# A change to a kernel

A Trainium2 kernel in raw Bass. Each change is traced through the code before it is run; then its result is given, and at the end why.

## The inputs

From the reference program:

~~~python
kernel_name = 'mk_vit_tower_postln_d1_tok_img1024_r4_b4d672'
~~~

The reference program's inputs, by name, type and shape:

~~~text
x: float32 [128, 3, 84, 84]
L0_tok_pixel_masks: float32 [4, 1, 168, 168]
L0_tok_conv_w: float32 [256, 3, 14, 14]
L0_tok_class_emb: float32 [256]
L0_tok_la_ln_q_g: float32 [256]
L0_tok_la_ln_q_b: float32 [256]
L0_tok_la_wq: float32 [256, 256]
L0_tok_la_ln_kv_g: float32 [256]
L0_tok_la_ln_kv_b: float32 [256]
L0_tok_la_wkv: float32 [256, 512]
L0_tok_la_proj_w: float32 [256, 256]
L0_tok_la_proj_b: float32 [256]
L0_tok_ga_ln_q_g: float32 [256]
L0_tok_ga_ln_q_b: float32 [256]
L0_tok_ga_wq: float32 [256, 256]
L0_tok_ga_ln_kv_g: float32 [256]
L0_tok_ga_ln_kv_b: float32 [256]
L0_tok_ga_wkv: float32 [256, 512]
L0_tok_ga_proj_w: float32 [256, 256]
L0_tok_ga_proj_b: float32 [256]
L0_tok_mod_w: float32 [256, 256]
L0_tok_mod_b: float32 [256]
L0_attn_Wq: float32 [256, 256]
L0_attn_bq: float32 [256]
L0_attn_Wk: float32 [256, 256]
L0_attn_bk: float32 [256]
L0_attn_Wv: float32 [256, 256]
L0_attn_bv: float32 [256]
L0_attn_rel_emb: float32 [16, 1023]
L0_ffn_W1: float32 [8, 256, 1024]
L0_ffn_b1: float32 [8, 1024]
L0_ffn_W2: float32 [8, 1024, 256]
L0_ffn_b2: float32 [8, 256]
L0_ffn_Wg: float32 [256, 8]
L0_ffn_bg: float32 [8]
~~~

## The kernel

This version passes the check below. Parts that the changes do not touch are left out, as marked.

~~~python
from contextlib import ExitStack
import concourse.bass as bass
from concourse import mybir
ALU = mybir.AluOpType
ACT = mybir.ActivationFunctionType
F32 = mybir.dt.float32
F32R = mybir.dt.float32r
U32 = mybir.dt.uint32
AX_X = mybir.AxisListType.X
EPS = 1e-5
def build(nc, x, conv_w, class_emb, q_g, q_b, wq, kv_g, kv_b, wkv, proj_w, proj_b, gq_g, gq_b, gwq,
          gkv_g, gkv_b, gwkv, gproj_w, gproj_b, mod_w, mod_b, aWq, abq, aWk, abk, aWv, abv, rel,
          W1, b1, W2, b2, Wg, bg, out):
    B, CIN, IMG, _ = x.shape
    C = conv_w.shape[0]
    PS = conv_w.shape[2]
    P = 128
    KC = C // P
    GRID = IMG // PS
    CS = 3
    NW = (GRID // CS) ** 2
    NP = CS * CS
# ... lines 23 to 25 left out
    T = NW + 1
    H16 = rel.shape[0]
    DK = C // H16
    E, _, HID = W1.shape
    J = HID // P
# ... lines 31 to 33 left out
    K = CL * PS
# ... lines 35 to 48 left out
    BANKS = -(-T // 2)
    with ExitStack() as ctx:
        def sb(name, shape, dt=F32):
            return ctx.enter_context(nc.sbuf_tensor(name, shape, dt))
        def sem(name):
            return ctx.enter_context(nc.semaphore(name))
        psum = ctx.enter_context(nc.psum_tensor("psum", [P, 8, 512], F32))
        PATCH_BANK = (0, 1, 2)
        CONV_BANK = (3, 4)
        TURN_BANK = 5
        RESULT_BANK = (6, 7)
        XT_BANK = (4, 5, 6)
        HIDDEN_BANK = (0, 2)
        EXPERT_BANK = 4
        GATE_BANK = 7
        ident = sb("ident", [P, P])
        minus_half = sb("minus_half", [P, 16])
# ... lines 66 to 72 stand in the diff
        b1_cols = cols[:, 0:E * J].rearrange("p (e j) -> p e j", e=E)
        kvg_cols = cols[:, E * J:E * J + KC]
        kvb_cols = cols[:, E * J + KC:E * J + 2 * KC]
        row = {name: sb("row_" + name, [P, width]) for name, width in (
            ("q_g", C), ("q_b", C), ("proj_b", C), ("gkv_g", C), ("gkv_b", C), ("gproj_b", C), ("mod_b", C),
            ("class", C), ("qkv_b", 3 * C), ("bg", E))}
# ... lines 79 to 98 left out
        def sbt(name, shape, dt=F32):
            return tokenizer_memory.enter_context(nc.sbuf_tensor(name, shape, dt))
# ... lines 101 to 134 left out
        def sbs(name, shape, dt=F32):
            return start_memory.enter_context(nc.sbuf_tensor(name, shape, dt))
# ... lines 137 to 140 left out
        row["gq_g"] = sbs("row_gq_g", [P, C])
        row["gq_b"] = sbs("row_gq_b", [P, C])
# ... lines 143 to 148 left out
        w1_raw = sb("w1_raw", [P, KC, HID])
        w2_raw = sb("w2_raw", [P, J, C])
# ... lines 151 to 160 left out
        xt_f = sb("xt_f", [P, KC, TOK])
        xt_hi = sb("xt_hi", [P, KC, TOK], F32R)
        xt_lo = sb("xt_lo", [P, KC, TOK], F32R)
        g8 = sb("g8", [P, 6, T, E])
# ... lines 165 to 171 stand in the diff
        h_lo = sb("h_lo", [P, 2, TOK], F32R)
        fin = sb("fin", [P, T, C])
        first_loaded = sem("first_loaded")
        early_loaded = sem("early_loaded")
        wkv_loaded = sem("wkv_loaded")
        late_loaded = sem("late_loaded")
        lines_loaded = [sem(f"lines_loaded_{r}") for r in range(CS)]
        w1_loaded = sem("w1_loaded")
        w2_loaded = sem("w2_loaded")
        stored = sem("stored")
        ident_made = sem("ident_made")
        consts_made = sem("consts_made")
# ... lines 184 to 213 left out
        shifted = sem("shifted")
        exp_done = sem("exp_done")
# ... lines 216 to 230 left out
        xt_turned = sem("xt_turned")
        xt_split = sem("xt_split")
        gate_scored = sem("gate_scored")
# ... lines 234 to 239 stand in the diff
        w_lo_done = sem("w_lo_done")
        hidden_done = sem("hidden_done")
        relu_done = sem("relu_done")
        h_hi_done = sem("h_hi_done")
        h_split = sem("h_split")
        hidden_used = sem("hidden_used")
        acc_ready = sem("acc_ready")
# ... lines 247 to 256 left out
        def extras(s):
            found = [(kind, w) for w in range(NW) for kind, at in
                     (("query", QUERY), ("proj", PROJ), ("mod", MOD), ("gkv", GKV), ("qkv", QKV))
                     if s == NP * w + at]
# ... lines 261 to 280 left out
        def copied(kind, w, part=0):
            return result_order.index((kind, w, part)) + 1
        def slot_of(t):
            w, n = divmod(t, NP)
            return n // CS, ((w % 2) * CS + n % CS) * PS
        VAR_ORDER = [found for s in range(STEPS) for found in
                     [("class", 0)] * (s == CLASSQ - 1)
# ... lines 288 to 294 stand in the diff
        def pair_products(eng, w, own, a, b):
            if own:
                return eng.tensor_tensor(prod[:, 0:w + 1, :], akv[:, T - 1 - w:T, 0:C],
                                         aq[:, w, :].unsqueeze(1).broadcast_to([P, w + 1, C]), ALU.mult)
            return eng.tensor_tensor(prod[:, w + 1 + a:w + 1 + b, :], aq[:, a:b, :],
                                     akv[:, T - 1 - w, 0:C].unsqueeze(1).broadcast_to([P, b - a, C]), ALU.mult)
        def weigh_tokens(eng, i):
            return eng.tensor_tensor(att_prod[:, i].rearrange("p j (h d) -> p j h d", h=H16),
                                     akv[:, :, C:2 * C].rearrange("p j (h d) -> p j h d", h=H16),
                                     att_s[:, 1, i].rearrange("p h j -> p j h").unsqueeze(3).broadcast_to(
                                         [P, T, H16, DK]), ALU.mult)
        block = ctx.enter_context(nc.Block())
        @block.sync
        def _(sp):
            rows_of = x.rearrange("b c (r k) x -> r b c (k x)", k=PS)
            def load_lines(hy, r):
                sp.dma_start(lines[:, r].rearrange("p (c k) x -> p c (k x)", c=CIN),
                             rows_of[hy * CS + r]).then_inc(lines_loaded[r], 16)
            def load(dst, src, which):
                sp.dma_start(dst, src).then_inc(which, 16)
            load(conv_raw[:], conv_w.rearrange("(h o) c y x -> o h (c y x)", o=P), first_loaded)
            load(rows_in[0:E * J], b1.rearrange("e (j p) -> (e j) p", p=P), early_loaded)
            load(rows_in[E * J:E * J + KC], kv_g.rearrange("(k p) -> k p", p=P), early_loaded)
            load(rows_in[E * J + KC:E * J + 2 * KC], kv_b.rearrange("(k p) -> k p", p=P), early_loaded)
            load_lines(0, 0)
            load(wkv_raw[:], wkv.rearrange("(k p) n -> p k n", p=P), wkv_loaded)
            load_lines(0, 1)
            load_lines(0, 2)
            for name, src in (("class", class_emb), ("gq_g", gq_g), ("gq_b", gq_b), ("q_g", q_g), ("q_b", q_b),
                              ("proj_b", proj_b), ("gkv_g", gkv_g), ("gkv_b", gkv_b), ("gproj_b", gproj_b),
                              ("mod_b", mod_b), ("bg", bg)):
                load(row[name][:], src.partition_broadcast(P), late_loaded)
            for dst, src in ((gwq_sb[:], gwq), (wq_sb[:], wq), (proj_sb[:], proj_w), (gwkv_sb[:], gwkv),
                             (mod_sb[:], mod_w), (gproj_sb[:], gproj_w), (qkv_w[:, :, 0:C], aWq),
                             (qkv_w[:, :, C:2 * C], aWk), (qkv_w[:, :, 2 * C:3 * C], aWv), (wg_sb[:], Wg)):
                load(dst, src.rearrange("(k p) n -> p k n", p=P), late_loaded)
# ... lines 331 to 352 stand in the diff
            sp.wait_ge(stored, 16 * T)
        def piece(j):
            if j < J // 2:
                k, h = divmod(j, J // 2 // KC)
                wide = HID * KC // (J // 2)
                cut = slice(h * wide, (h + 1) * wide)
                return w1_raw[:, k, cut], lambda u: w1_hi[u][:, k, cut], lambda u: w1_lo[u][:, k, cut]
            a = (j - J // 2) * 2
            return w2_raw[:, a:a + 2, :], lambda u: w2_hi[u][:, a:a + 2, :], lambda u: w2_lo[u][:, a:a + 2, :]
        @block.scalar
        def _(act):
            act.wait_ge(cols_turned, 1)
            nc.scalar.activation(cols[:], psum[:, RESULT_BANK[0], 0:E * J + 2 * KC], ACT.Copy).then_inc(cols_copied, 1)
            act.wait_ge(conv_mean_made, 1)
            for k in range(NK):
                nc.scalar.activation(conv_hi[0:K, k, 0:C], psum[0:K, k, 0:C], ACT.Identity,
                                     bias=conv_mean[0:K, 1, k:k + 1]).then_inc(conv_hi_done, 1)
            def patch_highs(t):
                if t >= 2:
                    act.wait_ge(conv_done, t - 1)
                for g, (a, b) in enumerate(GROUPS):
                    act.wait_ge(patch_turned, 2 * t + g + 1)
                    nc.scalar.activation(patch_hi[0:K, t % 2, a:b, :],
                                         psum[0:K, PATCH_BANK[(2 * t + g) % 3], 0:(b - a) * P],
                                         ACT.Copy).then_inc(patch_hi_done, 1)
            def copy_centred(t):
                act.wait_ge(conv_done, t + 1)
                if t >= CEN_RING:
                    act.wait_ge(turned, turn_order.index(("kv", t - CEN_RING)) + 1)
                    act.wait_ge(sumsq_done, t - CEN_RING + 1)
                    act.wait_ge(red_summed, t - CEN_RING + 1)
                nc.scalar.activation(cen[:, t % CEN_RING, :], psum[:, CONV_BANK[t % 2], 0:CW], ACT.Copy).then_inc(cen_copied, 1)
            def copy_turned(item):
# ... lines 386 to 391 left out
                nc.scalar.activation(dst, psum[:, TURN_BANK, 0:C], ACT.Copy).then_inc(turn_copied, 1)
# ... lines 393 to 417 left out
            for s in range(STEPS):
                if s < NT:
                    patch_highs(s)
                if s == 0:
                    act.wait_ge(kv_bias_made, 1)
                    nc.scalar.activation(kv_bias[:], psum[:, RESULT_BANK[1], :], ACT.Copy).then_inc(kv_bias_copied, 1)
# ... lines 424 to 435 left out
                for w in range(NW):
                    if s == NP * w + SCORE + 2:
                        act.wait_ge(shifted, w + 1)
                        nc.scalar.activation(score[:, 2], score[:, 1], ACT.Exp).then_inc(exp_done, 1)
                if SPLIT0 <= s < SPLIT0 + J:
                    j = s - SPLIT0
                    act.wait_ge(w1_loaded if j < J // 2 else w2_loaded, 16)
                    raw, hi, _ = piece(j)
                    nc.scalar.activation(hi(0), raw, ACT.Copy).then_inc(w_hi_done, 1)
                if s == GATT:
                    act.wait_ge(shifted, NW + 1)
                    nc.scalar.activation(gscore[:, 2], gscore[:, 1], ACT.Exp).then_inc(exp_done, 1)
            act.wait_ge(shifted, NW + 2)
            nc.scalar.activation(att_s[:, 2], att_s[:, 1], ACT.Exp).then_inc(exp_done, 1)
            for n, i in enumerate(XT_ORDER):
                act.wait_ge(xt_turned, n + 1)
                src = psum[:, XT_BANK[n % 3], 0:C].rearrange("p (k t) -> p k t", k=KC)
                nc.scalar.activation(xt_hi[:, :, i * P:(i + 1) * P], src, ACT.Copy)
                nc.scalar.activation(xt_f[:, :, i * P:(i + 1) * P], src, ACT.Copy).then_inc(xt_copied, 1)
            act.wait_ge(shifted, NW + 3)
# ... lines 456 to 486 stand in the diff
            pe.wait_ge(first_loaded, 16)
            for k in range(NK):
                for h in range(KC):
                    last = nc.tensor.transpose(psum[0:K, k, h * P:(h + 1) * P],
                                               conv_raw[:, h, START[k] * PS:START[k] * PS + K], ident[:])
            last.then_inc(conv_w_turned, 1)
            pe.wait_ge(early_loaded, 16 * 3)
            n = E * J + 2 * KC
            nc.tensor.transpose(psum[:, RESULT_BANK[0], 0:n], rows_in[:], ident[0:n, 0:n]).then_inc(cols_turned, 1)
            def kv_bias_product():
                pe.wait_ge(kvb_widened, 1)
                pe.wait_ge(wkv_loaded, 16)
                for k in range(KC):
                    last = nc.tensor.matmul(psum[:, RESULT_BANK[1], :], kvb_wide[:, k, :], wkv_raw[:, k, :],
                                            start=(k == 0), stop=(k == KC - 1))
                last.then_inc(kv_bias_made, 1)
            def turn_patches(t):
                pe.wait_ge(patches_gathered, t + 1)
                for g, (a, b) in enumerate(GROUPS):
# ... lines 506 to 510 left out
                    for k in range(a, b):
                        last = nc.tensor.transpose(psum[0:K, bank, (k - a) * P:(k - a + 1) * P],
                                                   patches[:, t % 3, START[k] * PS:START[k] * PS + K], ident[:])
                    last.then_inc(patch_turned, 1)
            def convolve(t):
# ... lines 516 to 525 left out
                for m, (p, w) in enumerate(passes):
                    last = nc.tensor.matmul(dst, p, w, start=(m == 0), stop=(m == len(passes) - 1))
                last.then_inc(conv_done, 1)
            def turn(item):
# ... lines 530 to 559 left out
                for k in range(KC):
                    last = nc.tensor.transpose(psum[:, TURN_BANK, k * P:(k + 1) * P],
                                               src[:, k * P:(k + 1) * P], ident[:])
                last.then_inc(turned, 1)
            def project(kind, w, part):
# ... lines 565 to 591 left out
                for m, (p, m_w) in enumerate(passes):
                    last = nc.tensor.matmul(psum[:, bank, 0:width], p, m_w, start=(m == 0),
                                            stop=(m == len(passes) - 1))
                last.then_inc(projected, 1)
            for s in range(STEPS):
# ... lines 597 to 600 left out
                if s == CLASSQ:
                    pe.wait_ge(late_loaded, 16 * LATE)
# ... lines 603 to 614 left out
            for n, i in enumerate(PE_SUMS):
                if i in POOL_QUERIES:
                    pe.wait_ge(pool_valued, POOL_QUERIES.index(i) + 1)
                else:
                    pe.wait_ge(dve_valued, DVE_QUERIES.index(i) + 1)
                pe.wait_ge(token_done, T)
                nc.tensor.matmul(psum[:, n, 0:C], ident[:], hs[:, i, :], start=True, stop=False)
                for j in range(T):
                    last = nc.tensor.matmul(psum[:, n, 0:C], ident[:], att_prod[:, i, j, :], start=False,
                                            stop=(j == T - 1))
                last.then_inc(values_summed, 1)
            for n, i in enumerate(XT_ORDER):
# ... lines 627 to 630 left out
                for k in range(KC):
                    last = nc.tensor.transpose(psum[:, XT_BANK[n % 3], k * P:(k + 1) * P],
                                               h1[:, i, k * P:(k + 1) * P], ident[:])
                last.then_inc(xt_turned, 1)
            pe.wait_ge(xt_copied, T)
            for i in range(T):
                for k in range(KC):
                    last = nc.tensor.matmul(psum[:, GATE_BANK, i * E:(i + 1) * E],
                                            xt_f[:, k, i * P:(i + 1) * P], wg_sb[:, k, :],
# ... lines 640 to 648 stand in the diff
                          ((w1_hi[u][:, k, cut], xt_hi[:, k, :]), (w1_hi[u][:, k, cut], xt_lo[:, k, :]),
                           (w1_lo[u][:, k, cut], xt_hi[:, k, :]))]
                for m, (w, xt) in enumerate(passes):
                    for a in range(2):
# ... lines 653 to 665 stand in the diff
                              (h_lo[:, j % 2, cut], w2_hi[u][:, j, :]))
                    for m, (h, w) in enumerate(passes):
# ... lines 668 to 715 stand in the diff
            def link(ins):
                chain[0] += 1
                ins.then_inc(pool_chain, 1)
                pool.wait_ge(pool_chain, chain[0])
            link(nc.gpsimd.memset(ident[:], 0.0))
# ... lines 721 to 726 stand in the diff
            def power(dst, src, done):
                nc.gpsimd.tensor_tensor(dst, src, minus_half[:, 0:src.shape[1]], ALU.pow).then_inc(done, 1)
            def sum_reduced(t):
# ... lines 730 to 737 left out
            def gather_patches(t):
# ... lines 739 to 744 left out
                nc.gpsimd.tensor_scalar(patches[:, t % 3, :].rearrange("p (l x) -> p l x", x=PS),
                                        lines[:, r, :, col:col + PS], 1.0, 0.0, ALU.mult, ALU.add
# ... lines 747 to 749 left out
            for k in range(KC):
                last = nc.gpsimd.tensor_copy(kvb_wide[:, k, :], kvb_cols[:, k:k + 1].broadcast_to([P, P]))
            last.then_inc(kvb_widened, 1)
            for s in range(STEPS):
# ... lines 754 to 757 left out
                for w in range(NW):
                    at = s - NP * w
                    if at == RED:
                        pool.wait_ge(var_done, VAR_ORDER.index(("red", w)) + 1)
# ... lines 762 to 766 left out
                        if w == 0:
                            pool.wait_ge(late_loaded, 16 * LATE)
# ... lines 769 to 787 left out
                    if at == LOCAL:
                        pool.wait_ge(var_done, VAR_ORDER.index(("local", w)) + 1)
# ... lines 790 to 798 left out
                if s == CLASSQ - 1:
                    pool.wait_ge(var_done, VAR_ORDER.index(("class", 0)) + 1)
                    power(rs[:, NW:T], ve[:, NW:T], rstd_done)
                if SPLIT0 <= s < SPLIT0 + J:
                    j = s - SPLIT0
                    raw, hi, lo = piece(j)
                    pool.wait_ge(w_hi_done, j + 1)
                    nc.gpsimd.tensor_tensor(lo(0), raw, hi(0).bitcast(F32), ALU.subtract).then_inc(w_lo_done, 1)
            pool.wait_ge(probs_done, NW + 2)
            for i in POOL_QUERIES:
                weigh_tokens(nc.gpsimd, i).then_inc(pool_valued, 1)
            pool.wait_ge(var_done, VAR_ORDER.index("attention") + 1)
            power(rs[:, 1:T], ve[:, 1:T], rstd_done)
# ... lines 812 to 817 stand in the diff
            pool.wait_ge(var_done, VAR_ORDER.index("output") + 1)
            power(rs[:], ve[:], rstd_done)
        @block.vector
        def _(dve):
            chain = [0]
            def link(ins):
                chain[0] += 1
                return ins.then_inc(dve_chain, 1)
            def settle():
                dve.wait_ge(dve_chain, chain[0])
            V = nc.vector
            dve.wait_ge(conv_w_turned, 1)
            link(V.tensor_reduce(conv_mean[0:K, 0, :], psum[0:K, 0:NK, 0:C], AX_X, ALU.add))
            settle()
            V.tensor_scalar(conv_mean[0:K, 1, :], conv_mean[0:K, 0, :], -1.0 / C, None, ALU.mult
                            ).then_inc(conv_mean_made, 1)
            link(V.tensor_scalar(conv_mean[0:K, 0, :], conv_mean[0:K, 0, :], 1.0 / C, None, ALU.mult))
            dve.wait_ge(conv_mean_made, 1)
            settle()
            mean_twice = conv_mean[0:K, 0, :].unsqueeze(2).broadcast_to([K, NK, 2])
            link(V.tensor_copy(conv_hi[0:K, :, C:CW], mean_twice))
            settle()
            link(V.tensor_tensor(conv_lo[0:K, :, C:CW], mean_twice, conv_hi[0:K, :, C:CW].bitcast(F32), ALU.subtract))
            for k in range(NK):
                dve.wait_ge(conv_hi_done, k + 1)
                V.scalar_tensor_tensor(out=conv_lo[0:K, k, 0:C], in0=psum[0:K, k, 0:C],
                                       scalar=conv_mean[0:K, 1, k:k + 1], in1=conv_hi[0:K, k, 0:C].bitcast(F32),
                                       op0=ALU.add, op1=ALU.subtract).then_inc(conv_w_centred, 1)
# ... lines 846 to 849 left out
            def split_wkv():
# ... lines 851 to 855 left out
                for k in range(KC):
                    last = V.scalar_tensor_tensor(out=wkv_lo[:, k, :], in0=wkv_raw[:, k, :], scalar=kvg_cols[:, k:k + 1],
                                                  in1=wkv_hi[:, k, :].bitcast(F32), op0=ALU.mult, op1=ALU.subtract)
                last.then_inc(wkv_split, 1)
            def patch_lows(t):
                for g, (a, b) in enumerate(GROUPS):
                    dve.wait_ge(patch_hi_done, 2 * t + g + 1)
                    V.tensor_tensor(patch_lo[0:K, t % 2, a:b, :],
                                    psum[0:K, PATCH_BANK[(2 * t + g) % 3], 0:(b - a) * P].rearrange(
                                        "p (k t) -> p k t", t=P),
                                    patch_hi[0:K, t % 2, a:b, :].bitcast(F32), ALU.subtract).then_inc(patch_lo_done, 1)
            def turn_low(t):
                dve.wait_ge(turn_copied, turn_order.index(("kv", t)) + 1)
                V.tensor_tensor(turn_lo[:, t % 2, :], psum[:, TURN_BANK, 0:C], turn_hi[:, t % 2, :].bitcast(F32),
                                ALU.subtract).then_inc(turn_lo_done, 1)
# ... lines 871 to 890 left out
            def reduced_query(w):
                dve.wait_ge(rstd_done, VAR_ORDER.index(("red", w)) + 1)
# ... lines 893 to 896 left out
                V.tensor_tensor(redln[:], work[:], row["q_b"][:], ALU.add).then_inc(redln_done, 1)
# ... lines 898 to 908 left out
            def softmax_shift(w):
# ... lines 910 to 917 left out
                V.tensor_tensor(score[:, 1], score[:, 0], stat8[:, 0, :].unsqueeze(1).broadcast_to([P, NP, H8]),
                                ALU.subtract).then_inc(shifted, 1)
            def softmax_weights(w):
                dve.wait_ge(exp_done, w + 1)
# ... lines 922 to 928 left out
                V.tensor_tensor(probe[:, 1], probe[:, 0], rstd[:, w, 0:NP].unsqueeze(2).broadcast_to([P, NP, H8]),
                                ALU.mult).then_inc(probs_done, 1)
# ... lines 931 to 935 left out
            def sum_values(w, part):
                cut = slice(part * C // 2, (part + 1) * C // 2)
# ... lines 938 to 948 left out
            def score_pairs(w):
                dve.wait_ge(qkv_done, w + 1)
                first = max(0, w - POOL_PAIRS)
# ... lines 952 to 964 left out
            for s in range(STEPS):
# ... lines 966 to 973 left out
                if s == CLASSQ - 1:
                    dve.wait_ge(late_loaded, 16 * LATE)
                    layer_norm_stats(row["class"][:], NW)
                if s == CLASSQ:
                    dve.wait_ge(rstd_done, VAR_ORDER.index(("class", 0)) + 1)
                    layer_norm(class_ln[:], row["class"][:], NW, row["gq_g"][:], row["gq_b"][:], class_ln_done)
                for w in range(NW):
                    at = s - NP * w
                    if at == RED:
# ... lines 983 to 988 left out
                        V.tensor_scalar(var_eps[:, w, NP:NP + 1], sumsq[:, w, NP:NP + 1], 1.0 / (C * NP * NP), EPS,
                                        ALU.mult, ALU.add).then_inc(var_done, 1)
# ... lines 991 to 1020 left out
                    if at == LOCAL + 1:
                        dve.wait_ge(rstd_done, VAR_ORDER.index(("local", w)) + 1)
                        layer_norm(kvln[:], local[:, w % 2, :], w, row["gkv_g"][:], row["gkv_b"][:], kvln_done)
                    if at == TOKEN:
                        dve.wait_ge(result_copied, copied("mod", w))
                        V.tensor_tensor(hs[:, w, :], res[:, 1, :], row["mod_b"][:], ALU.add).then_inc(token_done, 1)
# ... lines 1027 to 1034 left out
                if s == GATT:
# ... lines 1036 to 1038 left out
                    V.tensor_tensor(gscore[:, 1], gscore[:, 0], gstat[:, 0, :].unsqueeze(1).broadcast_to([P, NW, H8]),
                                    ALU.subtract).then_inc(shifted, 1)
                    dve.wait_ge(exp_done, NW + 1)
# ... lines 1042 to 1045 left out
                    V.tensor_tensor(gprob[:], gscore[:, 2], gstat[:, 2, :].unsqueeze(1).broadcast_to([P, NW, H8]),
                                    ALU.mult).then_inc(probs_done, 1)
# ... lines 1048 to 1053 left out
                if s == CLASSO + 2:
# ... lines 1055 to 1057 left out
                    V.tensor_tensor(hs[:, NW, :], work[:], row["class"][:], ALU.add).then_inc(token_done, 1)
# ... lines 1059 to 1072 left out
            V.tensor_tensor(att_s[:, 1], att_s[:, 0], att_m[:, 0].unsqueeze(3).broadcast_to(over_keys),
                            ALU.subtract).then_inc(shifted, 1)
            dve.wait_ge(exp_done, NW + 2)
# ... lines 1076 to 1079 left out
            V.tensor_tensor(att_s[:, 1], att_s[:, 2], att_m[:, 2].unsqueeze(3).broadcast_to(over_keys),
                            ALU.mult).then_inc(probs_done, 1)
# ... lines 1082 to 1084 left out
            for n, i in enumerate(DVE_SUMS):
                dve.wait_ge(dve_valued, DVE_QUERIES.index(i) + 1)
# ... lines 1087 to 1093 left out
            def stats(i):
                if i in PE_SUMS:
                    dve.wait_ge(values_summed, PE_SUMS.index(i) + 1)
# ... lines 1097 to 1106 left out
            dve.wait_ge(rstd_done, VAR_ORDER.index("attention") + 1)
            for n, i in enumerate(XT_ORDER):
                if i == 0:
                    dve.wait_ge(rstd_done, VAR_ORDER.index("attention_last") + 1)
                V.tensor_scalar(h1[:, i, :], attended(i), mv[:, i, 0:1], rs[:, i:i + 1], ALU.subtract, ALU.mult
                                ).then_inc(h1_done, 1)
            for n, i in enumerate(XT_ORDER):
                dve.wait_ge(xt_copied, n + 1)
                V.tensor_tensor(xt_lo[:, :, i * P:(i + 1) * P],
                                psum[:, XT_BANK[n % 3], 0:C].rearrange("p (k t) -> p k t", k=KC),
                                xt_hi[:, :, i * P:(i + 1) * P].bitcast(F32), ALU.subtract).then_inc(xt_split, 1)
            def normalise(src, dst, which, done):
# ... lines 1119 to 1122 left out
                    link(V.bn_aggr(mv[:, i, :], bn[:, i, :]))
                settle()
                V.tensor_scalar(ve[:], mv[:, :, 1], EPS, None, ALU.add).then_inc(var_done, 1)
                dve.wait_ge(rstd_done, VAR_ORDER.index(which) + 1)
# ... lines 1127 to 1186 stand in the diff
                                                  scalar=gates[:, i, bass.ds(e, 1)], in1=acc[:, i, :],
                                                  op0=ALU.mult, op1=ALU.add)
# ... lines 1189 to 1226 stand in the diff
    "L0_tok_la_ln_kv_g", "L0_tok_la_ln_kv_b", "L0_tok_la_wkv", "L0_tok_la_proj_w", "L0_tok_la_proj_b",
    "L0_tok_ga_ln_q_g", "L0_tok_ga_ln_q_b", "L0_tok_ga_wq", "L0_tok_ga_ln_kv_g", "L0_tok_ga_ln_kv_b",
    "L0_tok_ga_wkv", "L0_tok_ga_proj_w", "L0_tok_ga_proj_b", "L0_tok_mod_w", "L0_tok_mod_b",
    "L0_attn_Wq", "L0_attn_bq", "L0_attn_Wk", "L0_attn_bk", "L0_attn_Wv", "L0_attn_bv", "L0_attn_rel_emb",
# ... lines 1231 to 1249 left out
~~~

## The check

Each version is built for the chip and then run in the instruction-level simulator with its race detector on. The run must end, and the outputs must be finite and agree with the reference within bounds. A version can fail by a data race, a semaphore race, a deadlock, NaN or inf, wrong values, a read of memory that it has not written, or a refusal by the build. The simulator fills memory that was never written with NaN and refuses most reads of bytes that still belong to an earlier tile.

## Change 1, to the kernel above

~~~diff
--- before.py
+++ after.py
@@ -66,7 +66,7 @@
         iota8i = sb("iota8i", [P, E], mybir.dt.int32)
         iota8 = sb("iota8", [P, E])
         wg_sb = sb("wg_sb", [P, KC, E])
-        b2_sb = sb("b2_sb", [E, C])
+        ones = sb("ones", [P, 1])
         qkv_w = sb("qkv_w", [P, KC, 3 * C])
         rows_in = sb("rows_in", [E * J + 2 * KC, P])
         cols = sb("cols", [P, E * J + 2 * KC])
@@ -165,7 +165,11 @@
         gt = sb("gt", [P, 10, T])
         top_at = sb("top_at", [P, T, E], U32)
         gates = sb("gates", [P, T, E])
-        gates_t = sb("gates_t", [E, T, P])
+        gates_t = sb("gates_t", [T * E, P])
+        b2_wide = sb("b2_wide", [T * E, T, C])
+        gate_sums = sb("gate_sums", [P, E])
+        order = sb("order", [1, 4, E])
+        table = sb("table", [1, E], mybir.dt.int32)
         acc = sb("acc", [P, T, C])
         h_f = sb("h_f", [P, 2, TOK])
         h_hi = sb("h_hi", [P, 2, TOK], F32R)
@@ -234,6 +238,10 @@
         gates_done = sem("gates_done")
         gates_turned = sem("gates_turned")
         gates_t_copied = sem("gates_t_copied")
+        gates_summed = sem("gates_summed")
+        table_made = sem("table_made")
+        b2_cleared = sem("b2_cleared")
+        b2_loaded = sem("b2_loaded")
         gate_bias_done = sem("gate_bias_done")
         gate_bias_used = sem("gate_bias_used")
         w_hi_done = sem("w_hi_done")
@@ -288,7 +296,10 @@
                      + [("red", w) for w in range(NW) if s == NP * w + RED]
                      + [("local", w) for w in range(NW) if s == NP * w + LOCAL]]
         VAR_ORDER += ["attention", "attention_last", "output"]
-        LATE = 26
+        FIRST = (E - 2, E - 1)
+        OTHERS = E - 2
+        COUNT = OTHERS
+        LATE = 25
         POOL_PAIRS = 3
         def pairs_step(w):
             return NP * w + QKVB + 1 if w < NW else CLASSO + 5
@@ -331,22 +342,29 @@
             for n, src in enumerate((abq, abk, abv)):
                 load(row["qkv_b"][:, n * C:(n + 1) * C], src.partition_broadcast(P), late_loaded)
             load(rel_rows[:], rel[:, 0:2 * T - 1].partition_broadcast(P), late_loaded)
-            load(b2_sb[:], b2, late_loaded)
             for r in range(CS):
                 sp.wait_ge(patches_gathered, NP + CS * r + CS)
                 load_lines(1, r)
             sp.wait_ge(patches_gathered, NT)
-            sp.dma_start(w1_raw[:], W1[0].rearrange("(k p) h -> p k h", p=P)).then_inc(w1_loaded, 16)
-            sp.dma_start(w2_raw[:], W2[0].rearrange("(j p) c -> p j c", p=P)).then_inc(w2_loaded, 16)
+            sp.dma_start(w1_raw[:], W1[FIRST[0]].rearrange("(k p) h -> p k h", p=P)).then_inc(w1_loaded, 16)
+            sp.dma_start(w2_raw[:], W2[FIRST[0]].rearrange("(j p) c -> p j c", p=P)).then_inc(w2_loaded, 16)
             w1_rows = W1.rearrange("e (k p) h -> e p k h", p=P)
             w2_rows = W2.rearrange("e (j p) c -> e p j c", p=P)
-            with sp.Fori(1, E) as e:
-                sp.wait_ge(w_lo_done, J * e - J // 2)
+            def load_expert(k, e):
+                sp.wait_ge(w_lo_done, J * k - J // 2)
                 sp.dma_start(w1_raw[:], w1_rows[bass.ds(e, 1)].rearrange("e p k h -> (e p) k h")
                              ).then_inc(w1_loaded, 16)
-                sp.wait_ge(w_lo_done, J * e)
+                sp.wait_ge(w_lo_done, J * k)
                 sp.dma_start(w2_raw[:], w2_rows[bass.ds(e, 1)].rearrange("e p j c -> (e p) j c")
                              ).then_inc(w2_loaded, 16)
+            load_expert(1, FIRST[1])
+            sp.wait_ge(b2_cleared, 1)
+            for i in range(T):
+                sp.dma_start(b2_wide[i * E:(i + 1) * E, i, :], b2).then_inc(b2_loaded, 16)
+            sp.wait_ge(table_made, 1)
+            pairs = sp.value_load(table[0:1, COUNT:COUNT + 1], min_val=1, max_val=OTHERS // 2)
+            with sp.Fori(0, 2 * pairs) as i:
+                load_expert(i + 2, sp.value_load(table[0:1, bass.ds(i, 1)], min_val=0, max_val=OTHERS - 1))
             for i in range(T):
                 sp.wait_ge(fin_done, i + 1)
                 sp.dma_start(out[:, i, :], fin[:, i, :]).then_inc(stored, 16)
@@ -456,31 +474,37 @@
             nc.scalar.activation(g8[:, 2], g8[:, 1], ACT.Exp).then_inc(exp_done, 1)
             act.wait_ge(shifted, NW + 4)
             nc.scalar.activation(gt[:, 6], gt[:, 5], ACT.Exp).then_inc(exp_done, 1)
-            def relu(e, j):
-                act.wait_ge(hidden_done, J * e + j + 1)
+            def relu(k, e, j):
+                act.wait_ge(hidden_done, J * k + j + 1)
                 if j >= 2:
-                    act.wait_ge(h_split, J * e + j - 1)
+                    act.wait_ge(h_split, J * k + j - 1)
                 b = HIDDEN_BANK[j % 2]
                 nc.scalar.activation(h_f[:, j % 2, :].rearrange("p (a t) -> p a t", a=2),
                                      psum[:, b:b + 2, 0:HALF], ACT.Relu,
                                      bias=b1_cols[:, bass.ds(e, 1), j]).then_inc(relu_done, 1)
-            def split_high(e, u, j):
+            def split_high(k, u, j):
                 raw, hi, _ = piece(j)
                 if j == 0:
-                    act.wait_ge(w1_loaded, 16 * e + 16)
+                    act.wait_ge(w1_loaded, 16 * k + 16)
                 if j == J // 2:
-                    act.wait_ge(w2_loaded, 16 * e + 16)
+                    act.wait_ge(w2_loaded, 16 * k + 16)
                 nc.scalar.activation(hi(u), raw, ACT.Copy).then_inc(w_hi_done, 1)
-            def expert(e, u, more):
+            def expert(k, e, u, more=True):
                 for j in range(J):
-                    relu(e, j)
+                    relu(k, e, j)
                     if more:
-                        split_high(e + 1, 1 - u, j)
-            with act.Fori(0, E // 2 - 1) as i:
-                expert(2 * i, 0, True)
-                expert(2 * i + 1, 1, True)
-            expert(E - 2, 0, True)
-            expert(E - 1, 1, False)
+                        split_high(k + 1, 1 - u, j)
+            def expert_at(i):
+                return act.value_load(table[0:1, bass.ds(i, 1)], min_val=0, max_val=OTHERS - 1)
+            expert(0, FIRST[0], 0)
+            expert(1, FIRST[1], 1)
+            act.wait_ge(table_made, 1)
+            pairs = act.value_load(table[0:1, COUNT:COUNT + 1], min_val=1, max_val=OTHERS // 2)
+            with act.Fori(0, pairs - 1) as i:
+                expert(2 * i + 2, expert_at(2 * i), 0)
+                expert(2 * i + 3, expert_at(2 * i + 1), 1)
+            expert(2 * pairs, expert_at(2 * pairs - 2), 0)
+            expert(2 * pairs + 1, expert_at(2 * pairs - 1), 1, more=False)
         @block.tensor
         def _(pe):
             pe.wait_ge(ident_made, 1)
@@ -640,9 +664,9 @@
                                             start=(k == 0), stop=(k == KC - 1))
             last.then_inc(gate_scored, 1)
             pe.wait_ge(xt_split, T)
-            def hidden(e, u, j):
+            def hidden(n_slot, u, j):
                 if j >= 2:
-                    pe.wait_ge(relu_done, J * e + j - 1)
+                    pe.wait_ge(relu_done, J * n_slot + j - 1)
                 b = HIDDEN_BANK[j % 2]
                 cut = slice(j * P, (j + 1) * P)
                 passes = [(w, xt) for k in range(KC) for w, xt in
@@ -653,13 +677,13 @@
                         last = nc.tensor.matmul(psum[:, b + a, 0:HALF], w, xt[:, a * HALF:(a + 1) * HALF],
                                                 start=(m == 0), stop=(m == len(passes) - 1))
                 last.then_inc(hidden_done, 1)
-            def outer(e, u, j):
-                pe.wait_ge(h_split, J * e + j + 1)
+            def outer(n_slot, u, j):
+                pe.wait_ge(h_split, J * n_slot + j + 1)
                 if j == 0:
-                    pe.wait_ge(w_lo_done, J * e + J)
+                    pe.wait_ge(w_lo_done, J * n_slot + J)
                 for i in range(T):
                     if j == 0 and i % 2 == 0:
-                        pe.wait_ge(acc_ready, BANKS * e + i // 2 + 1)
+                        pe.wait_ge(acc_ready, BANKS * n_slot + i // 2 + 1)
                     dst = psum[:, EXPERT_BANK + i // 2, (i % 2) * C:(i % 2 + 1) * C]
                     cut = slice(i * P, (i + 1) * P)
                     passes = ((h_hi[:, j % 2, cut], w2_hi[u][:, j, :]), (h_hi[:, j % 2, cut], w2_lo[u][:, j, :]),
@@ -668,48 +692,49 @@
                         last = nc.tensor.matmul(dst, h, w, start=(j == 0 and m == 0 and i % 2 == 0),
                                                 stop=(j == J - 1 and m == 2), skip_group_check=True)
                 last.then_inc(hidden_used, 1)
-            def turn_gates(tiles):
-                for i in tiles:
-                    last = nc.tensor.transpose(psum[0:E, GATE_BANK, (i % 4) * P:(i % 4 + 1) * P], gates[:, i, :],
-                                               ident[:])
-                last.then_inc(gates_turned, 1)
             def second_bias(tiles):
-                for i in tiles:
-                    last = nc.tensor.matmul(psum[:, GATE_BANK, (i % 2) * C:(i % 2 + 1) * C], gates_t[:, i, :],
-                                            b2_sb[:], start=True, stop=True, skip_group_check=True)
-                last.then_inc(gate_bias_done, 1)
+                cut = slice(tiles[0], tiles[-1] + 1)
+                nc.tensor.matmul(psum[:, GATE_BANK, 0:len(tiles) * C], gates_t[:],
+                                 b2_wide[:, cut, :].rearrange("r t c -> r (t c)"),
+                                 start=True, stop=True).then_inc(gate_bias_done, 1)
             def beside(n):
-                if n == 1:
-                    pe.wait_ge(gates_done, 1)
-                    turn_gates(range(0, 4))
-                if n == 3:
+                if n == 5:
+                    pe.wait_ge(gates_done, 2)
+                    nc.tensor.matmul(psum[0:1, GATE_BANK, 0:E], ones[:], gate_sums[:], start=True, stop=True
+                                     ).then_inc(gates_summed, 1)
+                if n == 7:
+                    pe.wait_ge(table_made, 1)
+                    nc.tensor.transpose(psum[0:T * E, GATE_BANK, 0:P], gates.rearrange("p t e -> p (t e)"), ident[:]
+                                        ).then_inc(gates_turned, 1)
+                if n == J + 2:
+                    pe.wait_ge(b2_loaded, 16 * T)
                     pe.wait_ge(gates_t_copied, 1)
-                    turn_gates(range(4, T))
-                if n == 5:
-                    pe.wait_ge(gates_t_copied, 2)
                     second_bias(range(0, 2))
-                if n == 7:
+                if n == J + 4:
                     pe.wait_ge(gate_bias_used, 1)
                     second_bias(range(2, 4))
-                if n == J + 3:
+                if n == J + 6:
                     pe.wait_ge(gate_bias_used, 2)
                     second_bias(range(4, T))
-            def expert(e, u, more=True, beside=lambda j: None):
+            def expert(k, u, more=True, beside=lambda j: None):
                 for j in range(1, J):
-                    hidden(e, u, j)
-                    outer(e, u, j - 1)
+                    hidden(k, u, j)
+                    outer(k, u, j - 1)
                     beside(j)
                 if more:
-                    pe.wait_ge(w_lo_done, J * e + J + J // 2)
-                    hidden(e + 1, 1 - u, 0)
-                outer(e, u, J - 1)
+                    pe.wait_ge(w_lo_done, J * k + J + J // 2)
+                    hidden(k + 1, 1 - u, 0)
+                outer(k, u, J - 1)
             pe.wait_ge(w_lo_done, J // 2)
             hidden(0, 0, 0)
-            with pe.Fori(0, E // 2 - 1) as i:
-                expert(2 * i, 0)
-                expert(2 * i + 1, 1)
-            expert(E - 2, 0, beside=beside)
-            expert(E - 1, 1, more=False, beside=lambda j: beside(J + j))
+            expert(0, 0, beside=beside)
+            expert(1, 1, beside=lambda j: beside(J + j))
+            pairs = pe.value_load(table[0:1, COUNT:COUNT + 1], min_val=1, max_val=OTHERS // 2)
+            with pe.Fori(0, pairs - 1) as i:
+                expert(2 * i + 2, 0)
+                expert(2 * i + 3, 1)
+            expert(2 * pairs, 0)
+            expert(2 * pairs + 1, 1, more=False)
         @block.gpsimd
         def _(pool):
             chain = [0]
@@ -721,6 +746,7 @@
             nc.gpsimd.affine_select(out=ident[:], in_=ident[:], compare_op=ALU.not_equal, fill=1.0, base=0,
                                     pattern=[[-1, P]], channel_multiplier=1).then_inc(ident_made, 1)
             nc.gpsimd.memset(minus_half[:], -0.5)
+            nc.gpsimd.memset(ones[:], 1.0)
             nc.gpsimd.iota(iota8i[:], pattern=[[1, E]], base=0, channel_multiplier=0).then_inc(consts_made, 1)
             pool.wait_ge(consts_made, 1)
             nc.gpsimd.tensor_copy(iota8[:], iota8i[:]).then_inc(consts_made, 1)
@@ -812,6 +838,7 @@
             pool.wait_ge(var_done, VAR_ORDER.index("attention_last") + 1)
             power(rs[:, 0:1], ve[:, 0:1], rstd_done)
             pool.wait_ge(h1_done, T)
+            nc.gpsimd.memset(b2_wide[:], 0.0).then_inc(b2_cleared, 1)
             for b in range(BANKS):
                 cut = slice(2 * b, min(2 * b + 2, T))
                 nc.gpsimd.tensor_copy(acc[:, cut, :], h1[:, cut, :]).then_inc(acc_ready, 1)
@@ -1127,60 +1154,91 @@
                 for i in range(T):
                     V.tensor_scalar(dst[:, i, :], src[:, i, :], mv[:, i, 0:1], rs[:, i:i + 1], ALU.subtract, ALU.mult
                                     ).then_inc(done, 1)
-            dve.wait_ge(gate_scored, 1)
             per_token = [P, T, E]
-            link(V.tensor_tensor(g8[:, 0], psum[:, GATE_BANK, 0:T * E].rearrange("p (t e) -> p t e", e=E),
-                                 row["bg"][:].unsqueeze(1).broadcast_to(per_token), ALU.add))
-            settle()
-            link(V.tensor_reduce(gt[:, 0], g8[:, 0], AX_X, ALU.max))
-            settle()
-            V.tensor_tensor(g8[:, 1], g8[:, 0], gt[:, 0].unsqueeze(2).broadcast_to(per_token), ALU.subtract
-                            ).then_inc(shifted, 1)
-            dve.wait_ge(exp_done, NW + 3)
-            link(V.tensor_reduce(gt[:, 1], g8[:, 2], AX_X, ALU.add))
-            settle()
-            link(V.reciprocal(gt[:, 2], gt[:, 1]))
-            settle()
-            link(V.tensor_tensor(g8[:, 3], g8[:, 2], gt[:, 2].unsqueeze(2).broadcast_to(per_token), ALU.mult))
-            settle()
-            for i in range(T):
-                link(V.max(g8[:, 4, i], g8[:, 3, i]))
-            settle()
-            for i in range(T):
-                link(V.max_index(top_at[:, i], g8[:, 4, i], g8[:, 3, i]))
-            V.tensor_tensor(gt[:, 5], g8[:, 4, :, 1], g8[:, 4, :, 0], ALU.subtract).then_inc(shifted, 1)
-            settle()
-            link(V.tensor_copy(gt[:, 3:5], top_at[:, :, 0:2].rearrange("p t k -> p k t")))
-            dve.wait_ge(exp_done, NW + 4)
-            link(V.tensor_scalar(gt[:, 7], gt[:, 6], 1.0, None, ALU.add))
-            settle()
-            link(V.reciprocal(gt[:, 8], gt[:, 7]))
-            settle()
-            link(V.tensor_tensor(gt[:, 9], gt[:, 6], gt[:, 8], ALU.mult))
-            settle()
-            dve.wait_ge(consts_made, 2)
-            for i in range(T):
-                for k in range(2):
+            def gate_logits():
+                dve.wait_ge(gate_scored, 1)
+                link(V.tensor_tensor(g8[:, 0], psum[:, GATE_BANK, 0:T * E].rearrange("p (t e) -> p t e", e=E),
+                                     row["bg"][:].unsqueeze(1).broadcast_to(per_token), ALU.add))
+                settle()
+                link(V.tensor_reduce(gt[:, 0], g8[:, 0], AX_X, ALU.max))
+                settle()
+                V.tensor_tensor(g8[:, 1], g8[:, 0], gt[:, 0].unsqueeze(2).broadcast_to(per_token), ALU.subtract
+                                ).then_inc(shifted, 1)
+            def gate_probs():
+                dve.wait_ge(exp_done, NW + 3)
+                link(V.tensor_reduce(gt[:, 1], g8[:, 2], AX_X, ALU.add))
+                settle()
+                link(V.reciprocal(gt[:, 2], gt[:, 1]))
+                settle()
+                link(V.tensor_tensor(g8[:, 3], g8[:, 2], gt[:, 2].unsqueeze(2).broadcast_to(per_token), ALU.mult))
+                settle()
+                for i in range(T):
+                    link(V.max(g8[:, 4, i], g8[:, 3, i]))
+                settle()
+            def gate_choice():
+                for i in range(T):
+                    link(V.max_index(top_at[:, i], g8[:, 4, i], g8[:, 3, i]))
+                V.tensor_tensor(gt[:, 5], g8[:, 4, :, 1], g8[:, 4, :, 0], ALU.subtract).then_inc(shifted, 1)
+                settle()
+                link(V.tensor_copy(gt[:, 3:5], top_at[:, :, 0:2].rearrange("p t k -> p k t")))
+            def pair_softmax():
+                dve.wait_ge(exp_done, NW + 4)
+                link(V.tensor_scalar(gt[:, 7], gt[:, 6], 1.0, None, ALU.add))
+                settle()
+                link(V.reciprocal(gt[:, 8], gt[:, 7]))
+                settle()
+                link(V.tensor_tensor(gt[:, 9], gt[:, 6], gt[:, 8], ALU.mult))
+                settle()
+                dve.wait_ge(consts_made, 2)
+            def spread_gate(k):
+                for i in range(T):
                     link(V.tensor_scalar(g8[:, 5 * (1 - k), i], iota8[:], gt[:, 3 + k, i:i + 1], gt[:, 8 + k, i:i + 1],
                                          ALU.is_equal, ALU.mult))
-            settle()
-            V.tensor_tensor(gates[:], g8[:, 0], g8[:, 5], ALU.add).then_inc(gates_done, 1)
-            dve.wait_ge(gates_done, 1)
-            def split_hidden(e, j, first=False):
-                dve.wait_ge(relu_done, J * e + j + 1)
+            def join_gates():
+                settle()
+                V.tensor_tensor(gates[:], g8[:, 0], g8[:, 5], ALU.add).then_inc(gates_done, 1)
+                dve.wait_ge(gates_done, 1)
+                V.tensor_reduce(gate_sums[:], gates.rearrange("p t e -> p e t"), AX_X, ALU.add
+                                ).then_inc(gates_done, 1)
+            def make_table():
+                BIG = float(E)
+                link(V.memset(order[0:1, 0, :], -1.0))
+                settle()
+                link(V.tensor_scalar(order[0:1, 0, 0:OTHERS], iota8[0:1, 0:OTHERS], -1.0, BIG - 1, ALU.mult, ALU.add))
+                dve.wait_ge(gates_summed, 1)
+                link(V.tensor_scalar(order[0:1, 1, :], psum[0:1, GATE_BANK, 0:E], 0.0, BIG, ALU.is_gt, ALU.mult))
+                settle()
+                link(V.tensor_tensor(order[0:1, 0, 0:OTHERS], order[0:1, 0, 0:OTHERS], order[0:1, 1, 0:OTHERS], ALU.add))
+                settle()
+                link(V.max(order[0:1, 2, :], order[0:1, 0, :]))
+                settle()
+                link(V.tensor_scalar(order[0:1, 1, :], order[0:1, 2, :], BIG, BIG, ALU.is_ge, ALU.mult))
+                link(V.tensor_scalar(order[0:1, 3, :], order[0:1, 2, :], -1.0, BIG - 1, ALU.mult, ALU.add))
+                settle()
+                link(V.tensor_tensor(order[0:1, 3, 0:OTHERS], order[0:1, 3, 0:OTHERS], order[0:1, 1, 0:OTHERS], ALU.add))
+                link(V.tensor_scalar(order[0:1, 3, COUNT:COUNT + 1], order[0:1, 1, 2:3], 1.0 / BIG, 1.0, ALU.mult, ALU.add))
+                for at in range(4, OTHERS, 2):
+                    settle()
+                    link(V.scalar_tensor_tensor(out=order[0:1, 3, COUNT:COUNT + 1], in0=order[0:1, 1, at:at + 1],
+                                                scalar=1.0 / BIG, in1=order[0:1, 3, COUNT:COUNT + 1],
+                                                op0=ALU.mult, op1=ALU.add))
+                settle()
+                V.tensor_copy(table[0:1, :], order[0:1, 3, :]).then_inc(table_made, 1)
+            def split_hidden(k, j, first=False):
+                dve.wait_ge(relu_done, J * k + j + 1)
                 if j != 1 and not (j == 0 and first):
-                    dve.wait_ge(hidden_used, J * e + j - 1)
+                    dve.wait_ge(hidden_used, J * k + j - 1)
                 V.tensor_copy(h_hi[:, j % 2, :], h_f[:, j % 2, :]).then_inc(h_hi_done, 1)
-                dve.wait_ge(h_hi_done, J * e + j + 1)
+                dve.wait_ge(h_hi_done, J * k + j + 1)
                 V.tensor_tensor(h_lo[:, j % 2, :], h_f[:, j % 2, :], h_hi[:, j % 2, :].bitcast(F32), ALU.subtract
                                 ).then_inc(h_split, 1)
-            def split_low(e, u, j):
+            def split_low(k, u, j):
                 raw, hi, lo = piece(j)
-                dve.wait_ge(w_hi_done, J * e + j + 1)
+                dve.wait_ge(w_hi_done, J * k + j + 1)
                 V.tensor_tensor(lo(u), raw, hi(u).bitcast(F32), ALU.subtract).then_inc(w_lo_done, 1)
-            def add_expert(e):
-                dve.wait_ge(hidden_used, J * e + J)
-                dve.wait_ge(acc_ready, BANKS * e + BANKS)
+            def add_expert(k, e):
+                dve.wait_ge(hidden_used, J * k + J)
+                dve.wait_ge(acc_ready, BANKS * k + BANKS)
                 for i in range(T):
                     last = V.scalar_tensor_tensor(out=acc[:, i, :],
                                                   in0=psum[:, EXPERT_BANK + i // 2, (i % 2) * C:(i % 2 + 1) * C],
@@ -1189,38 +1247,55 @@
                     if i % 2 == 1 or i == T - 1:
                         last.then_inc(acc_ready, 1)
             def beside(n):
-                if n in (2, 4):
-                    dve.wait_ge(gates_turned, n // 2)
-                    a, b = (0, 4) if n == 2 else (4, T)
-                    V.tensor_copy(gates_t[:, a:b, :], psum[0:E, GATE_BANK, 0:(b - a) * P].rearrange(
-                        "e (i t) -> e i t", t=P)).then_inc(gates_t_copied, 1)
-                if n in (6, J + 1, J + 5):
-                    r = (6, J + 1, J + 5).index(n)
+                if n == 1:
+                    gate_probs()
+                if n == 2:
+                    gate_choice()
+                if n == 3:
+                    pair_softmax()
+                    spread_gate(0)
+                if n == 4:
+                    spread_gate(1)
+                    join_gates()
+                if n == 6:
+                    make_table()
+                if n == J + 1:
+                    dve.wait_ge(gates_turned, 1)
+                    V.tensor_copy(gates_t[:], psum[0:T * E, GATE_BANK, 0:P]).then_inc(gates_t_copied, 1)
+                if n in (J + 3, J + 5, J + 7):
+                    r = (J + 3, J + 5, J + 7).index(n)
                     a, b = 2 * r, min(2 * r + 2, T)
                     dve.wait_ge(gate_bias_done, r + 1)
-                    dve.wait_ge(acc_ready, BANKS * (E - 2 + n // J) + BANKS)
+                    dve.wait_ge(acc_ready, BANKS * 2)
                     V.tensor_tensor(acc[:, a:b, :], psum[:, GATE_BANK, 0:(b - a) * C].rearrange("p (i c) -> p i c", c=C),
                                     acc[:, a:b, :], ALU.add).then_inc(gate_bias_used, 1)
-                if n in (7, J + 7):
-                    dve.wait_ge(gate_bias_used, 1 if n == 7 else BANKS)
-            def expert(e, u, more=True, beside=lambda j: None):
+                if n == J + 7:
+                    dve.wait_ge(gate_bias_used, BANKS)
+            def expert(k, e, u, more=True, beside=lambda j: None):
                 if more:
-                    split_low(e + 1, 1 - u, 0)
+                    split_low(k + 1, 1 - u, 0)
                 for j in range(1, J):
-                    split_hidden(e, j)
+                    split_hidden(k, j)
                     if more:
-                        split_low(e + 1, 1 - u, j)
+                        split_low(k + 1, 1 - u, j)
                     beside(j)
                 if more:
-                    split_hidden(e + 1, 0)
-                add_expert(e)
+                    split_hidden(k + 1, 0)
+                add_expert(k, e)
+            def expert_at(i):
+                return dve.value_load(table[0:1, bass.ds(i, 1)], min_val=0, max_val=OTHERS - 1)
+            gate_logits()
             split_hidden(0, 0, first=True)
-            with dve.Fori(0, E // 2 - 1) as i:
-                expert(2 * i, 0)
-                expert(2 * i + 1, 1)
-            expert(E - 2, 0, beside=beside)
-            expert(E - 1, 1, more=False, beside=lambda j: beside(J + j))
-            dve.wait_ge(acc_ready, BANKS * E + BANKS)
+            expert(0, FIRST[0], 0, beside=beside)
+            expert(1, FIRST[1], 1, beside=lambda j: beside(J + j))
+            dve.wait_ge(table_made, 1)
+            pairs = dve.value_load(table[0:1, COUNT:COUNT + 1], min_val=1, max_val=OTHERS // 2)
+            with dve.Fori(0, pairs - 1) as i:
+                expert(2 * i + 2, expert_at(2 * i), 0)
+                expert(2 * i + 3, expert_at(2 * i + 1), 1)
+            expert(2 * pairs, expert_at(2 * pairs - 2), 0)
+            expert(2 * pairs + 1, expert_at(2 * pairs - 1), 1, more=False)
+            dve.wait_ge(acc_ready, 2 * BANKS * pairs + 3 * BANKS)
             normalise(acc, fin, "output", fin_done)
 _INS = [
     "x", "L0_tok_conv_w", "L0_tok_class_emb", "L0_tok_la_ln_q_g", "L0_tok_la_ln_q_b", "L0_tok_la_wq",
~~~

### Trace

Step 1. The hunks, in order.
- Allocation: `b2_sb` goes, `ones [P,1]` comes.
- Allocation: `gates_t` becomes `[T*E, P]`; `b2_wide`, `gate_sums`, `order` and `table` are new.
- Semaphores: `gates_summed`, `table_made`, `b2_cleared`, `b2_loaded`.
- Constants: `FIRST`, `OTHERS`, `COUNT`; `LATE` goes from 26 to 25.
- SP: loads two fixed experts, then b2 blocks, then a table-driven loop.
- ACT: slot `k` and expert `e` are separated; runtime `pairs`; the two gate exponentials stay above.
- PE: `hidden` and `outer` go by slot; gate sum, gate transpose and bias products in bank 7 move beside slots 0 and 1.
- Pool: memsets of `ones` and `b2_wide`.
- DVE, first part: the gate code is cut into functions; `make_table` is new.
- DVE, second part: `beside` calls these during slot 0; `gate_logits()` and `split_hidden(0, 0, first=True)` come first.

Step 2. Sizes. `iota8`, `V.max` over E and the old gate tiling point to E = 8. `turn_gates(range(4, T))` and three bias rounds point to T = 5, so BANKS = 3. The `J + 7` case with j below J suggests J = 8. The banks suggest C = 256. `gates_t` is then [40, 128] and `b2_wide` [40, 5, 256], so two tiles fill 512 fp32 columns, one PSUM bank. Per partition the growth is about 5120 - 2048 - 1024 plus some 200 bytes, near 2.2 KiB. The total cannot be formed.

Step 3. `LATE`. Exactly one `late_loaded` load is removed (`b2_sb`), so 25 matches the loads issued if 26 did before. This closes.

Step 4. Is the table arithmetic right? Row 0 holds 7 - e for e in 0..5 and -1 in 6 and 7. A used expert gets +8, giving 15 - e. `V.max` sorts in descending order. Row 1 is 8 where the sorted value is at least 8. Row 3 is 7 - v: e for unused, e - 8 for used, and adding row 1 restores e. `COUNT` = 6 receives 1 + used(position 2) + used(position 4), so 1 to 3 pairs. Padding experts have zero gates. `settle()` stands between each dependent pair, and `iota8` is covered by `dve.wait_ge(consts_made, 2)` in `pair_softmax`. The values are sound.

Step 5. Is `b2_wide` complete before use? Pool clears it and increments `b2_cleared`. SP waits for 1, then issues five DMAs on `b2_loaded` into disjoint blocks. PE waits `16 * T`, all of them, so the full count means all landed. The off-diagonal blocks are the zeros of the memset. Ordered.

Step 6. Bank 7. The gate sum is written after `gates_done` 2, which follows the DVE read of the logits. `make_table` reads it after `gates_summed`; the transpose waits `table_made`; its copy increments `gates_t_copied`, which PE awaits before `second_bias`. Later rounds wait `gate_bias_used`. No two engines meet there. GPSIMD is not given a PSUM operand.

Step 7. Does moving the gate work beside slot 0 keep ACT and DVE able to proceed? ACT's order, unchanged in the diff context, is:
- `act.wait_ge(shifted, NW + 3)`, exponential of `g8`, `exp_done` NW + 3;
- `act.wait_ge(shifted, NW + 4)`, exponential of `gt[:, 5]`, `exp_done` NW + 4;
- only then `expert(0, FIRST[0], 0)`, whose first instruction is the relu of j = 0.

DVE's order is:
- `gate_logits()`, increments `shifted` to NW + 3;
- `split_hidden(0, 0, first=True)`, which begins `dve.wait_ge(relu_done, J * k + j + 1)`, that is 1;
- `expert(0, ...)`: `split_low(1, 1, 0)` waiting `w_hi_done` J + 1, `split_hidden(0, 1)`, `beside(1)`, and so on to `beside(2)` with `gate_choice()`, the increment to NW + 4.

Step 8. Could anything else raise `shifted` to NW + 4? The increments are NW from `softmax_shift`, one at GATT, one from the `att_s` subtract (ACT waits NW + 2 for it), one in `gate_logits` and one in `gate_choice`. The fifth kind is needed. Could `relu_done` reach 1 otherwise? Its only increment is in `relu`, on ACT, behind the wait for NW + 4. The old DVE code ran the whole gate chain before `split_hidden(0, 0, first=True)`, so both shifts came earlier. Each engine has its own program counter, as the Trainium skill's architecture overview has it, and runs its stream in order, so neither wait can be passed. ACT waits for `gate_choice`; DVE waits for the relu before reaching it. This is a cycle on every schedule.

Step 9. The rest, under the assumption that the cycle were absent. PE at `beside(5)` needs `gates_done` 2 from DVE `beside(4)`. DVE `beside(6)` needs `gates_summed` from PE `beside(5)`. PE `beside(7)` needs `table_made` from `beside(6)`. These do not cross. With pairs = 3 the loops run twice, the tail ending at slot 7. SP issues 2 * pairs loads, slots 2 to 2 * pairs + 1, matching. The last `acc_ready` wait, 6 * pairs + 9, equals 3 from Pool plus 3 times (2 * pairs + 2) slots.

Step 10. Can the build stop it first? `gates.rearrange` is called on the tensor itself, and `value_load` feeds loop bounds and `bass.ds`. The Trainium skill does not say anything against either; a small chance of refusal remains. Nothing printed before the stall shows an unordered access.

Step 11. Weighing. The cycle between `act.wait_ge(shifted, NW + 4)` and the DVE wait for `relu_done` 1 is certain and is met right after `gate_logits`. PE, SP and Pool then stall or finish behind it. The forecast is a deadlock.

Verdict before the run: it deadlocks (chance of passing: 3 in 100).

### Result

The version deadlocked.

~~~text
DeadlockException: Deadlock detected!
simulate(): machine quiescent with 23 timeline(s) still parked — deadlock:
  core 0 I-106: parked on SemWait { wait: SyncWait { sync_type: semaphore, id: 166, ant_name: Some("table_made"), wait_mode: sem_ge_imm, wait_value: Some(1), wait_reg: None }, receive_overhead_ns: 0 }
  core 0 I-3084: parked on SemWait { wait: SyncWait { sync_type: semaphore, id: 176, ant_name: Some("h_split"), wait_mode: sem_ge_imm, wait_value: Some(1), wait_reg: None }, receive_overhead_ns: 12 }
  core 0 I-4927: parked on SemWait { wait: SyncWait { sync_type: semaphore, id: 136, ant_name: Some("var_done"), wait_mode: sem_ge_imm, wait_value: Some(12), wait_reg: None }, receive_overhead_ns: 35 }
  core 0 I-5731: parked on SemWait { wait: SyncWait { sync_type: semaphore, id: 174, ant_name: Some("relu_done"), wait_mode: sem_ge_imm, wait_value: Some(1), wait_reg: None }, receive_overhead_ns: 7 }
[cut]
~~~

## Trying a fix

Steps 7 and 8 hold. The message shows DVE at `relu_done` 1, PE at `h_split` 1 and SP at `table_made` 1; ACT's wait for `shifted` is likely cut. The second exponential has to run beside slot 0, after `gate_choice` can be reached and before ACT needs anything behind `pair_softmax`.

~~~diff
--- before.py
+++ after.py
@@ -473,6 +473,8 @@
             act.wait_ge(shifted, NW + 3)
             nc.scalar.activation(g8[:, 2], g8[:, 1], ACT.Exp).then_inc(exp_done, 1)
-            act.wait_ge(shifted, NW + 4)
-            nc.scalar.activation(gt[:, 6], gt[:, 5], ACT.Exp).then_inc(exp_done, 1)
+            def beside(n):
+                if n == 3:
+                    act.wait_ge(shifted, NW + 4)
+                    nc.scalar.activation(gt[:, 6], gt[:, 5], ACT.Exp).then_inc(exp_done, 1)
             def relu(k, e, j):
                 act.wait_ge(hidden_done, J * k + j + 1)
@@ -490,12 +492,13 @@
                     act.wait_ge(w2_loaded, 16 * k + 16)
                 nc.scalar.activation(hi(u), raw, ACT.Copy).then_inc(w_hi_done, 1)
-            def expert(k, e, u, more=True):
+            def expert(k, e, u, more=True, beside=lambda j: None):
                 for j in range(J):
                     relu(k, e, j)
                     if more:
                         split_high(k + 1, 1 - u, j)
+                    beside(j)
             def expert_at(i):
                 return act.value_load(table[0:1, bass.ds(i, 1)], min_val=0, max_val=OTHERS - 1)
-            expert(0, FIRST[0], 0)
+            expert(0, FIRST[0], 0, beside=beside)
             expert(1, FIRST[1], 1)
             act.wait_ge(table_made, 1)
~~~

At ACT's `beside(3)`, relu and high splits 0 to 3 are issued, which is all that DVE needs from ACT's slot 0 to reach `gate_choice` and `pair_softmax`. The first later ACT wait on work behind `pair_softmax` is at relu 6. The counts of `shifted` and `exp_done` and their order stay, and no memory is added. The risk is the gate table, bias products and runtime loops, which the stall kept from running; their counts close on recount. Chance of passing: 82 in 100.

The patched version passed the check.

The pass bears out the cause. Moving one exponential restores the order and cures the fault; the table, the slots and the moved gate work stay. ScalarE's relus 4 and later of slot 0 still wait for `gate_choice`; relus 0 to 3 no longer do. By the printed waits, the calls at n == 2, 4 or 5 would do as well. The two hunks work only together, and the patched version was not run on a chip.

## Why change 1 failed

The rule comes from the code and the Trainium skill's architecture overview: each engine has its own instruction stream, and the streams meet only through semaphores. A wait therefore needs an increment that can be reached without any work behind that wait.

Before the change, the same ScalarE wait stood before the relus, but VectorE raised both shifts before `split_hidden(0, 0, first=True)`, so the order held. A chip would hang too; not run.

The trace in hindsight. Steps 7 and 8 decided it, and they hold. Recounted: 25 late loads remain (11 + 10 + 3 + 1), and `6 * pairs + 9` equals 3 + 3 * (2 * pairs + 2). Step 2 inferred T = 5 from tiling; the message's `var_done` 12 agrees, as 1 + 4 + 4 + 3 with NW = 4. E, J and C follow from the printed code and input shapes. The runs settle step 10's doubt about the build: `gates.rearrange` and the `value_load` bounds are accepted. The table arithmetic, the bank 7 handoffs and the slot counts are kept by the patched version, which passed the check.

To carry over. When a chain that bounces between two engines is moved later in one engine's stream, list the other engine's waits on that chain and check that no instruction behind them is needed before the moved increment.
